# A change to a kernel

A Trainium2 kernel in Tile. Each change is traced through the code before it is run; then its result is given, and at the end why.

## The inputs

The reference program's inputs, by name, type and shape:

~~~text
x: float32 [2708, 512]
adj: float32 [2708, 2708]
L0_gnn_W: float32 [512, 512]
L0_gnn_b: float32 [512]
L2_gnn_W_sa: float32 [512, 512]
L2_gnn_a_sa: float32 [1, 1024]
L2_gnn_W_gcnb: float32 [512, 512]
L2_gnn_b_gcnb: float32 [512]
L2_gnn_Wa: float32 [1, 1024]
L2_gnn_ba: float32 [1]
L2_gnn_Wb: float32 [1, 1024]
L2_gnn_bb: float32 [1]
L3_gnn_weight: float32 [512, 512]
~~~

## The kernel

This version passes the check below. Parts that the changes do not touch are left out, as marked.

~~~python
from contextlib import ExitStack, contextmanager
import concourse.bass as bass
import concourse.tile as tile
from concourse import mybir
from concourse.masks import make_identity
from concourse._compat import with_exitstack
F32 = mybir.dt.float32
F32R = mybir.dt.float32r
BF16 = mybir.dt.bfloat16
F16 = mybir.dt.float16
I32 = mybir.dt.int32
AF = mybir.ActivationFunctionType
ALU = mybir.AluOpType
AX = mybir.AxisListType
PSUM = bass.MemoryType.PSUM
DRAM = bass.MemoryType.DRAM
P = 128
LN_EPS = 1e-5
HEAD_EPS = 1e-12
SUM_EPS = 1e-5
SLOPE = 0.01
MASKED = 1e30
WHOLE128 = 1.5 * 2.0**30
ROOM = (0, 9, 8, 7, 7, 6, 6, 6, 5, 5, 5, 5, 5, 4, 4, 4, 4, 4, 4, 4, 4, 1)
DIRECT = {1: (0, 1), 2: (0,), 3: (0,), 5: (0,), 8: (0,), 9: (0,),
          13: (0,), 14: (0,), 15: (0,), 16: (0,), 17: (0,)}
GROUPS = (
    (1,), (2, 3), (4, 5, 6), (7, 8, 9), (10, 11, 12), (13, 14, 15), (16, 17, 18), (19, 20), (21,),
)
WHOLE3 = 5
AHEAD3 = 5
FETCHES3 = 3
def over_partitions(row: bass.AP, n: int):
    return bass.AP(tensor=row.tensor, offset=row.offset, ap=[[0, P], [1, n]])
@with_exitstack
def dense_layers(
    ctx: ExitStack,
    tc: tile.TileContext,
    x: bass.AP,
    adj: bass.AP,
    adj_t: bass.AP,
    w0_t: bass.AP,
    b0: bass.AP,
    w_sa: bass.AP,
    a_sa: bass.AP,
    w_gcnb: bass.AP,
    b_gcnb: bass.AP,
    wa: bass.AP,
    ba: bass.AP,
    wb: bass.AP,
    bb: bass.AP,
    w3_t: bass.AP,
    out: bass.AP,
):
    nc = tc.nc
    N, D = x.shape
    KC = D // P
    NB = -(-N // P)
    W = 2 * P
    NG = -(-N // W)
    CH = 3
    NFULL = N // P
    AHEAD = 6
    PREP = 2
    def rows(b: int) -> int:
        return min(P, N - b * P)
    def width(g: int) -> int:
        return min(W, N - g * W)
    def blocks(g: int):
        return [b for b in (2 * g, 2 * g + 1) if b < NB]
    parts = [(j, min(CH, NFULL - j), P) for j in range(0, NFULL, CH)]
    if N % P:
        parts.append((NFULL, 1, N % P))
    NPART = len(parts)
    PER_LAYER = NG * NPART
    const = ctx.enter_context(tc.tile_pool(name="const", bufs=1))
    feat = ctx.enter_context(tc.tile_pool(name="feat", bufs=1))
    fa_ctx = ctx.enter_context(ExitStack())
    stream = ctx.enter_context(tc.tile_pool(name="stream", bufs=AHEAD + 1))
    work = ctx.enter_context(tc.tile_pool(name="work", bufs=2))
    small = ctx.enter_context(tc.tile_pool(name="small", bufs=4))
    ps_mm = ctx.enter_context(tc.tile_pool(name="ps_mm", bufs=6, space=PSUM))
    ps_sm = ctx.enter_context(tc.tile_pool(name="ps_sm", bufs=2, space=PSUM))
    fb = [feat.tile([P, D], F32, tag=f"fb{b}", name=f"fb{b}") for b in range(NB)]
    fc = [feat.tile([P, D], F32, tag=f"fc{b}", name=f"fc{b}") for b in range(NB)]
    fa_pool = fa_ctx.enter_context(tc.tile_pool(name="feat_a", bufs=1))
    fa = [fa_pool.tile([P, D], F32, tag=f"fa{b}", name=f"fa{b}") for b in range(NB)]
    ident = const.tile([P, P], F32, name="ident")
    make_identity(nc, ident)
    ident_b = const.tile([P, P], BF16, name="ident_b")
    nc.vector.tensor_copy(ident_b, ident)
    ones = const.tile([P, 1], F32, name="ones")
    nc.vector.memset(ones, 1.0)
    half = const.tile([P, NB], F32, name="half")
    nc.vector.memset(half, 0.5)
    neg_half = const.tile([P, 1], F32, name="neg_half")
    nc.vector.memset(neg_half, -0.5)
    b0_row = const.tile([P, D], F32, name="b0_row")
    nc.scalar.dma_start(b0_row, over_partitions(b0, D))
    bg_row = const.tile([P, D], F32, name="bg_row")
    nc.scalar.dma_start(bg_row, over_partitions(b_gcnb, D))
    ba_col = const.tile([P, 1], F32, name="ba_col")
    nc.scalar.dma_start(ba_col, over_partitions(ba, 1))
    bb_col = const.tile([P, 1], F32, name="bb_col")
    nc.scalar.dma_start(bb_col, over_partitions(bb, 1))
    row_sum = const.tile([P, NB], F32, name="row_sum")
    row_cnt = const.tile([P, NB], F32, name="row_cnt")
    dinv = const.tile([P, NB], F32, name="dinv")
    head = const.tile([P, NB], F32, name="head")
    rdeg = const.tile([P, NB], F32, name="rdeg")
    nc.vector.memset(row_sum, 1.0)
    nc.vector.memset(row_cnt, 1.0)
    cols = const.tile([P, NB, 6], F32, name="cols")
    nc.vector.memset(cols, 1.0)
    chunk_of = {}
    issued = [0]
    def load_until(k: int):
        while issued[0] <= min(k, 4 * PER_LAYER - 1):
            i = issued[0]
            g, part = divmod(i % PER_LAYER, NPART)
            j0, nj, r = parts[part]
            w = width(g)
            t = stream.tile([P, CH, W], F32, tag="adj", name=f"adj{i}")
            nc.sync.dma_start(
                t[:r, :nj, :w],
                adj_t[j0 * P : j0 * P + (nj - 1) * P + r, g * W : g * W + w].rearrange(
                    "(j p) i -> p j i", p=r
                ),
            )
            chunk_of[i] = t
            issued[0] += 1
    def run_layer(layer: int, products, prep, finish):
        base = layer * PER_LAYER
        ready = {}
        acc = {}
        for k in range(PER_LAYER):
            for q in range(k, min(k + PREP, PER_LAYER - 1) + 1):
                if q not in ready:
                    load_until(base + q + (AHEAD - PREP))
                    ready[q] = prep(*divmod(q, NPART), chunk_of.pop(base + q))
            g, part = divmod(k, NPART)
            operands = ready.pop(k)
            if part == 0:
                acc = {
                    b: [ps_mm.tile([P, D], F32, tag="mm", name=f"l{layer}_{n}_{b}") for n in products]
                    for b in blocks(g)
                }
            j0, nj, r = parts[part]
            for jj in range(nj):
                j = j0 + jj
                for ib, b in enumerate(blocks(g)):
                    m = rows(b)
                    for ps, terms in zip(acc[b], operands):
                        for n, (lhs, rhs) in enumerate(terms):
                            nc.tensor.matmul(
                                ps[:m, :],
                                lhs[:r, jj, ib * P : ib * P + m],
                                rhs[j][:r, :],
                                start=(j == 0 and n == 0),
                                stop=(j == NB - 1 and n == len(terms) - 1),
                            )
            if part == NPART - 1:
                for b in blocks(g):
                    finish(b, *acc[b])
    def transposed(pool, src, b: int, dt, eye, name: str):
        m = rows(b)
        ps = ps_sm.tile([P, KC, P], dt, tag="sm", name=f"{name}p{b}")
        for k in range(KC):
            nc.tensor.transpose(ps[:, k, :m], src[:m, k * P : (k + 1) * P], eye[:m, :m])
        t = pool.tile([P, KC, P], dt, tag=name, name=f"{name}{b}", bufs=2)
        nc.scalar.copy(t[:, :, :m], ps[:, :, :m])
        return t
    def project(xt, b: int, weight, name: str):
        m = rows(b)
        ps = ps_mm.tile([P, D], F32, tag="mm", name=f"{name}{b}")
        for k in range(KC):
            nc.tensor.matmul(
                ps[:m, :], xt[:, k, :m], weight[:, k, :], start=(k == 0), stop=(k == KC - 1)
            )
        return ps
    def as_row(dst, src, name: str):
        for b0_ in range(0, NB, KC):
            ps = ps_sm.tile([P, KC * P], F32, tag="sm", name=f"{name}{b0_}")
            n = 0
            for b in range(b0_, min(b0_ + KC, NB)):
                m = rows(b)
                nc.tensor.transpose(
                    ps[:, n : n + m], src(b)[:m].to_broadcast([m, P]), ident[:m, :m]
                )
                n += m
            nc.scalar.copy(dst[:, b0_ * P : b0_ * P + n], ps[:, :n])
    def layernorm(dst, t, m: int, name: str):
        st = small.tile([P, 6], F32, tag="st", name=f"st_{name}")
        nc.vector.bn_stats(st[:m], t[:m])
        mv = small.tile([P, 2], F32, tag="mv", name=f"mv_{name}")
        nc.vector.bn_aggr(mv[:m], st[:m])
        rs = small.tile([P, 1], F32, tag="rs", name=f"rs_{name}")
        nc.vector.tensor_scalar(rs[:m], mv[:m, 1:2], LN_EPS, None, op0=ALU.add)
        nc.gpsimd.tensor_tensor(rs[:m], rs[:m], neg_half[:m], op=ALU.pow)
        nc.vector.tensor_scalar(
            dst[:m], t[:m], mv[:m, 0:1], rs[:m], op0=ALU.subtract, op1=ALU.mult
        )
    def weights(dst, src):
        nc.scalar.dma_start(dst, src.rearrange("(k p) o -> p k o", p=P))
    with tc.tile_pool(name="pre0", bufs=1) as pre:
        w0 = pre.tile([P, KC, D], F32, name="w0")
        weights(w0, w0_t)
        for b in range(NB):
            m = rows(b)
            nc.scalar.dma_start(fb[b][:m], x[b * P : b * P + m, :])
            ar = pre.tile([P, N], F32, tag="arow", name=f"arow{b}", bufs=2)
            nc.sync.dma_start(ar[:m], adj[b * P : b * P + m, :])
            xt = transposed(pre, fb[b], b, F32, ident, "xt0_")
            ps = project(xt, b, w0, "y0_")
            nc.scalar.activation(ar[:m], ar[:m], AF.Copy, accum_out=row_sum[:m, b : b + 1])
            nc.vector.tensor_scalar(
                ar[:m], ar[:m], 0.0, 0.0, op0=ALU.is_gt, op1=ALU.add,
                accum_out=row_cnt[:m, b : b + 1],
            )
            dc = dinv[:m, b : b + 1]
            nc.vector.tensor_scalar(dc, row_sum[:m, b : b + 1], 1.0, None, op0=ALU.add)
            nc.gpsimd.tensor_tensor(dc, dc, neg_half[:m], op=ALU.pow)
            nc.vector.tensor_scalar(fc[b][:m], ps[:m], dc, None, op0=ALU.mult)
            nc.vector.tensor_tensor(fb[b][:m], fb[b][:m], b0_row[:m], op=ALU.add)
        nc.gpsimd.tensor_tensor(head, row_cnt, half, op=ALU.pow)
        nc.vector.tensor_scalar(head, head, HEAD_EPS, None, op0=ALU.max)
        nc.vector.reciprocal(head, head)
        nc.vector.tensor_tensor(rdeg, row_cnt, head, op=ALU.mult)
        nc.vector.tensor_tensor(rdeg, rdeg, row_sum, op=ALU.add)
        nc.vector.reciprocal(rdeg, rdeg)
    def finish0(b, ps):
        m = rows(b)
        t = work.tile([P, D], F32, tag="t", name=f"t0_{b}")
        nc.vector.tensor_tensor(t[:m], ps[:m], fc[b][:m], op=ALU.add)
        nc.vector.scalar_tensor_tensor(
            t[:m], t[:m], dinv[:m, b : b + 1], fb[b][:m], op0=ALU.mult, op1=ALU.add
        )
        layernorm(fa[b], t, m, f"0_{b}")
    run_layer(0, ["y"], lambda g, part, a: [[(a, fc)]], finish0)
    with tc.tile_pool(name="l1", bufs=1) as l1:
        head_row = l1.tile([P, N], F32, name="head_row")
        as_row(head_row, lambda b: head[:, b : b + 1], "head_")
        def prep1(g, part, a):
            j0, nj, r = parts[part]
            w = width(g)
            inc = l1.tile([P, CH, W], F32, tag="inc", name=f"inc{g}_{part}", bufs=PREP + 2)
            row = head_row[:r, None, g * W : g * W + w].to_broadcast([r, nj, w])
            av = a[:r, :nj, :w]
            nc.vector.scalar_tensor_tensor(
                inc[:r, :nj, :w], av, 0.0, row, op0=ALU.is_gt, op1=ALU.mult
            )
            nc.vector.tensor_tensor(inc[:r, :nj, :w], inc[:r, :nj, :w], av, op=ALU.add)
            return [[(inc, fa)]]
        def finish1(b, ps):
            m = rows(b)
            t = work.tile([P, D], F32, tag="t", name=f"t1_{b}")
            nc.vector.scalar_tensor_tensor(
                t[:m], ps[:m], rdeg[:m, b : b + 1], fa[b][:m], op0=ALU.mult, op1=ALU.add
            )
            layernorm(fb[b], t, m, f"1_{b}")
        run_layer(1, ["e"], prep1, finish1)
    with tc.tile_pool(name="l2", bufs=1) as l2:
        sl_row = l2.tile([P, N], F32, name="sl_row")
        with tc.tile_pool(name="pre2", bufs=1) as pre:
            wsa = pre.tile([P, KC, D], F32, name="wsa")
            weights(wsa, w_sa)
            wg = pre.tile([P, KC, D], F32, name="wg")
            weights(wg, w_gcnb)
            a_rows = pre.tile([P, 2 * D], F32, name="a_rows")
            nc.scalar.dma_start(a_rows, over_partitions(a_sa, 2 * D))
            vrows = pre.tile([4 * KC, P], F32, name="vrows")
            nc.scalar.dma_start(vrows[: 2 * KC], wa.rearrange("o (c q) -> (o c) q", q=P))
            nc.scalar.dma_start(vrows[2 * KC :], wb.rearrange("o (c q) -> (o c) q", q=P))
            vec = pre.tile([P, 6, KC], F32, name="vec")
            pv = ps_sm.tile([P, KC * P], F32, tag="sm", name="pv")
            nc.tensor.transpose(pv[:, : 4 * KC], vrows, ident[: 4 * KC, : 4 * KC])
            nc.vector.tensor_copy(vec[:, 0:4, :].rearrange("p t k -> p (t k)"), pv[:, : 4 * KC])
            for s in range(2):
                for k in range(KC):
                    scr = work.tile([P, D], F32, tag="t", name=f"scr{s}_{k}")
# ... lines 281 to 284 left out
            for b in range(NB):
# ... lines 286 to 289 left out
                pc = ps_sm.tile([P, KC * P], F32, tag="sm", name=f"pc{b}")
# ... lines 291 to 300 left out
        with tc.tile_pool(name="main2", bufs=2) as main:
            sums = {}
            def prep2(g, part, a):
# ... lines 304 to 306 left out
                if part == 0:
                    sums[g] = [
                        main.tile([P, W], F32, tag=f"sum_{n}", name=f"sum_{n}{g}") for n in "eab"
                    ]
                se, sa, sb = sums[g]
                z = main.tile([P, CH, W], F32, tag="z", name=f"z{g}_{part}", bufs=2)
# ... lines 313 to 319 left out
                e = main.tile([P, CH, W], F32, tag="e", name=f"e{g}_{part}", bufs=PREP + 2)
# ... lines 321 to 339 left out
            def finish2(b, p_b, p_a):
                m = rows(b)
                g, ib = divmod(b, 2)
                pc = ps_sm.tile([P, KC * P], F32, tag="sm", name=f"ps2_{b}")
# ... lines 344 to 347 left out
                att = small.tile([P, 4], F32, tag="att", name=f"att{b}")
# ... lines 349 to 355 left out
                t = work.tile([P, D], F32, tag="t", name=f"t2_{b}")
# ... lines 357 to 368 left out
    l3 = ctx.enter_context(tc.tile_pool(name="l3", bufs=1))
    xw = [l3.tile([P, D], F32R, tag=f"xw{b}", name=f"xw{b}") for b in range(NB)]
    with tc.tile_pool(name="pre3", bufs=1) as pre:
        bw = pre.tile([P, KC, D], BF16, name="bw")
        for k in range(KC):
            w3 = pre.tile([P, D], F32, tag="w3", name=f"w3_{k}")
            nc.scalar.dma_start(w3, w3_t[k * P : (k + 1) * P, :])
            neg = pre.tile([P, D], F32, tag="neg", name=f"neg{k}")
# ... lines 377 to 380 left out
        for b in range(NB):
            m = rows(b)
            bx = pre.tile([P, D], BF16, tag="bx", name=f"bx{b}", bufs=2)
# ... lines 384 to 387 left out
    def prep3(g, part, a):
        j0, nj, r = parts[part]
        w = width(g)
        av = a[:r, :nj, :w]
        hi = l3.tile([P, CH, W], F32R, tag="hi", name=f"hi{g}_{part}", bufs=PREP + 2)
        lo = l3.tile([P, CH, W], F32R, tag="lo", name=f"lo{g}_{part}", bufs=PREP + 2)
        nc.scalar.copy(hi[:r, :nj, :w], av)
        nc.vector.tensor_tensor(
            lo[:r, :nj, :w], av, hi[:r, :nj, :w].bitcast(F32), op=ALU.subtract
        )
        return [[(lo, xw), (hi, xw)]]
    def finish3(b, ps):
        m = rows(b)
        t = work.tile([P, D], F32, tag="t", name=f"t3_{b}")
        nc.vector.scalar_tensor_tensor(
            t[:m], ps[:m], 0.0, fb[b][:m], op0=ALU.max, op1=ALU.add
        )
        o = work.tile([P, D], F32, tag="o", name=f"o{b}")
        layernorm(o, t, m, f"3_{b}")
        nc.scalar.dma_start(out[b * P : b * P + m, :], o[:m])
    run_layer(3, ["o"], prep3, finish3)
@with_exitstack
def sparse_layers(ctx, tc, x, adj, adj_t, w0_t, b0, w_sa, a_sa, w_gcnb, b_gcnb, wa, ba, wb, bb, w3_t,
                  out, over):
    nc = tc.nc
    N, D = x.shape
    KC = D // P
    NB = -(-N // P)
    PAD = N
    FW = D + 4
    def rows(b: int) -> int:
        return min(P, N - b * P)
    def direct(b: int):
        return tuple(range(NB)) if b == 0 else DIRECT.get(b, ())
    def tiles(b: int) -> int:
        return len(direct(b)) + ROOM[b]
    const = ctx.enter_context(tc.tile_pool(name="s_const", bufs=1))
    feat = ctx.enter_context(tc.tile_pool(name="s_feat", bufs=1))
    small = ctx.enter_context(tc.tile_pool(name="s_small", bufs=4))
    dram = ctx.enter_context(tc.tile_pool(name="s_dram", bufs=1, space=DRAM))
    f = [feat.tile([P, FW], F32, tag=f"f{b}", name=f"f{b}") for b in range(NB)]
    f0_other = feat.tile([P, FW], F32, tag="f0_other", name="f0_other")
    first = [f[0], f0_other]
    packed = [feat.tile([P, NB, P], F32, tag="a0", name="a0")] + [
        feat.tile([P, tiles(b), rows(b)], F32, tag=f"a{b}", name=f"a{b}") for b in range(1, NB)
    ]
    index_of = {
        g[0]: const.tile([P, sum(ROOM[b] for b in g)], I32, tag=f"i{g[0]}", name=f"i{g[0]}")
# ... lines 436 to 441 left out
    y_rows = dram.tile([PAD + P, D], F32, tag="y_rows", name="y_rows")
    x1_rows = dram.tile([PAD + P, D], F32, tag="x1_rows", name="x1_rows")
    x2_rows = dram.tile([PAD + P, FW], F32, tag="x2_rows", name="x2_rows")
    xw_rows = dram.tile([PAD + P, D], F16, tag="xw_rows", name="xw_rows")
    ident = const.tile([P, P], F32, name="s_ident")
    make_identity(nc, ident)
    ones = const.tile([P, 1], F32, name="s_ones")
    nc.vector.memset(ones, 1.0)
    ones_b = const.tile([P, 1], BF16, name="s_ones_b")
    nc.vector.memset(ones_b, 1.0)
    neg_half = const.tile([P, 1], F32, name="s_neg_half")
    nc.vector.memset(neg_half, -0.5)
    row_sum = const.tile([P, NB], F32, name="s_row_sum")
    nc.vector.memset(row_sum, 1.0)
    dinv = const.tile([P, NB], F32, name="s_dinv")
    rdeg = const.tile([P, NB], F32, name="s_rdeg")
    found = const.tile([P, NB], F32, name="s_found")
    nc.vector.memset(found, 0.0)
    dia = const.tile([P, NB], F32, name="s_dia")
    dia_own = const.tile([P, NB], F32, name="s_dia_own")
    nc.vector.memset(dia_own, 0.0)
    dia_pos = const.tile([P, NB], F32, name="s_dia_pos")
    own0 = const.tile([P, NB], F32, name="s_own0")
    own1 = const.tile([P, NB], F32, name="s_own1")
    head0_row = const.tile([P, P], F32, name="s_head0_row")
    vl_row = const.tile([P, D], F32, name="s_vl_row")
    for t in (*f, f0_other):
        nc.vector.memset(t[:, D + 1 :], 0.0)
    def own_by_itself(b: int) -> bool:
        return b not in direct(b)
    def gathered(pool, dst_w: int, src, b: int, i: int, dtype=F32):
        t = pool.tile([P, FW if dst_w > D else D], dtype, tag="xg", name=f"xg{b}_{i}")
        nc.gpsimd.indirect_dma_start(
            out=t[:, :dst_w], out_offset=None, in_=src[:, :],
            in_offset=bass.IndirectOffsetOnAxis(ap=index[b][:, i : i + 1], axis=0),
        )
        return t
    @contextmanager
    def in_order():
# ... lines 481 to 485 left out
        for i in traced[start:]:
            if i.engine in ahead:
                tc.add_manual_dep(
# ... lines 489 to 495 left out
    def rsqrt_of(dst, v, m: int, n: int, name: str):
        r = small.tile([P, 2, 4], F32, tag="rsqs", name=f"rsqs_{name}")
        r0, r1 = r[:m, 0, :n], r[:m, 1, :n]
        nc.scalar.activation(r0, v, AF.Sqrt)
        newton(dst, v, r0, r1, n)
    def newton(dst, v, r0, r1, n: int):
        nc.vector.reciprocal(r0, r0)
        if n == 1:
            nc.vector.scalar_tensor_tensor(r1, r0, v, r0, op0=ALU.mult, op1=ALU.mult)
        else:
            nc.vector.tensor_tensor(r1, r0, v, op=ALU.mult)
            nc.vector.tensor_tensor(r1, r1, r0, op=ALU.mult)
        nc.vector.tensor_scalar(r1, r1, -0.5, 1.5, op0=ALU.mult, op1=ALU.add)
        nc.vector.tensor_tensor(dst, r0, r1, op=ALU.mult)
    def layernorm(dst, t, m: int, name: str, on_pool: bool = False, on_act: bool = False):
        st = small.tile([P, 6], F32, tag="st", name=f"st_{name}")
        nc.vector.bn_stats(st[:m], t[:m])
        mv = small.tile([P, 2], F32, tag="mv", name=f"mv_{name}")
        nc.vector.bn_aggr(mv[:m], st[:m])
        rs = small.tile([P, 2], F32, tag="rs", name=f"rs_{name}")
# ... lines 516 to 531 left out
    ps_mm = l01_ps.enter_context(tc.tile_pool(name="s_ps_mm", bufs=2, reuse_waits="tile", space=PSUM))
    l0_ps = ctx.enter_context(ExitStack())
    ps_t = l0_ps.enter_context(
        tc.tile_pool(name="s_ps_t", bufs=1, side="right", reuse_waits="tile", space=PSUM)
    )
    ps_s = l0_ps.enter_context(
        tc.tile_pool(name="s_ps_s", bufs=1, side="right", reuse_waits="tile", space=PSUM)
    )
    l01 = ctx.enter_context(ExitStack())
    heads = l01.enter_context(tc.tile_pool(name="s_heads", bufs=1, reuse_waits="tile"))
    head_row = heads.tile([P, N], F32, name="s_head_row")
    with tc.tile_pool(name="s_pre", bufs=1) as pre:
        TM = max(ROOM)
        TS = max(sum(ROOM[b] for b in g) for g in GROUPS)
        GM = max(len(g) for g in GROUPS)
        NT = NB + 3
        CUT = (NB // 2) * P
        arows = {}
        row_sums = pre.tile([P, NB, 2], F32, name="s_row_sums")
        def place_of_x(b: int):
            return f[b] if b else first[1]
        def load(b: int):
            m = rows(b)
            arows[b] = []
            for c0, c1 in ((0, CUT), (CUT, N)):
                ar = pre.tile([P, CUT], F32, tag="arow", name=f"arow{b}_{c0}", bufs=4)
                nc.sync.dma_start(ar[:m, : c1 - c0], adj[b * P : b * P + m, c0:c1])
                arows[b].append(ar[:m, : c1 - c0])
        def load_x(b: int):
            m = rows(b)
            nc.sync.dma_start(place_of_x(b)[:m, :D], x[b * P : b * P + m, :])
            nc.sync.dma_start(packed[0][:m, b, :], adj_t[b * P : b * P + m, 0:P])
# ... lines 564 to 567 left out
        w0 = pre.tile([P, KC, D], F32, name="s_w0")
        nc.scalar.dma_start(w0, w0_t.rearrange("(k p) o -> p k o", p=P))
        zero = pre.tile([P, D], F32, tag="y", name="s_zero", bufs=3)[:, :P]
# ... lines 571 to 577 left out
        masked = pre.tile([P, FW - D], F32, name="s_masked")
# ... lines 579 to 582 left out
        tri = pre.tile([P, P], F32, name="s_tri")
# ... lines 584 to 588 left out
        step = pre.tile([P, P], BF16, name="s_step")
# ... lines 590 to 593 left out
        off_dia = pre.tile([P, P], BF16, name="s_off_dia")
        nc.vector.tensor_scalar(off_dia, ident, 0.0, None, op0=ALU.is_equal)
        slot = pre.tile([P, TM * P], mybir.dt.int16, name="s_slot")
        nc.gpsimd.iota(slot, pattern=[[1, TM * P]], base=0, channel_multiplier=0)
        turn_i = pre.tile([P, TM], I32, name="s_turn_i")
        nc.gpsimd.iota(turn_i, pattern=[[P, TM]], base=1, channel_multiplier=1)
        order = pre.tile([P, TM], F32, name="s_order")
        nc.vector.tensor_copy(order, turn_i)
        start_i = pre.tile([P, NB], I32, name="s_start_i")
        nc.gpsimd.iota(start_i, pattern=[[P, NB]], base=-PAD, channel_multiplier=0)
        start = pre.tile([P, NB], F32, name="s_start")
        nc.vector.tensor_copy(start, start_i)
        lane_i = pre.tile([P, GM], I32, name="s_lane_i")
        nc.gpsimd.iota(lane_i, pattern=[[0, GM]], base=0, channel_multiplier=1)
        lane = pre.tile([P, GM], BF16, name="s_lane")
        nc.vector.tensor_copy(lane, lane_i)
        keep = pre.tile([P, GM, NB], BF16, name="s_keep")
        nc.vector.memset(keep, 1.0)
        nc.vector.memset(keep[:, :, 0:1], 0.0)
        def sum_rows(b: int):
            m = rows(b)
            for h, ar in enumerate(arows[b]):
                unused = pre.tile([P, CUT], mybir.dt.uint8, tag="unused", name=f"unused{b}_{h}", bufs=1)
                nc.scalar.activation(
                    unused[:m, : ar.shape[1]], ar, AF.Copy, accum_out=row_sums[:m, b, h : h + 1]
                )
        def degree(b: int):
            m = rows(b)
            deg = small.tile([P, 1], F32, tag="deg", name=f"deg{b}")
            nc.vector.scalar_tensor_tensor(
                deg[:m], row_sums[:m, b, 0:1], 1.0, row_sums[:m, b, 1:2], op0=ALU.add, op1=ALU.add
            )
            degree_of[b] = deg
        degree_of = {}
        def root(b: int):
            m = rows(b)
            deg = degree_of[b]
            root_ = small.tile([P, 2], F32, tag="root", name=f"root{b}")
            nc.scalar.activation(root_[:m, 0:1], deg[:m], AF.Sqrt)
            degree_of[b] = (deg, root_)
        def inverse_root(b: int):
            m = rows(b)
            deg, root_ = degree_of.pop(b)
            newton(dinv[:m, b : b + 1], deg[:m], root_[:m, 0:1], root_[:m, 1:2], 1)
        search = {}
        group_of = {b: g for g in GROUPS for b in g}
        def mark(b: int):
# ... lines 641 to 643 left out
            if i == 0:
                find = ps_s.tile([P, D], F32, tag="find", name=f"find{b}", bufs=2)
# ... lines 646 to 651 left out
            mask = pre.tile([P, NB * P], BF16, tag="mask", name=f"mask{b}", bufs=2)
            nc.vector.memset(mask[:, N:], 0.0)
            for ar, c0 in zip(arows[b], (0, CUT)):
# ... lines 655 to 658 left out
                if own_by_itself(b) and 0 <= own < ar.shape[1]:
# ... lines 660 to 663 left out
                    scr = small.tile([P, P], F32, tag="dia", name=f"dia{b}", bufs=1)
# ... lines 665 to 675 left out
        def own_diagonal(b: int):
            if own_by_itself(b):
                g, m = group_of[b], rows(b)
                nc.vector.scalar_tensor_tensor(
                    dia_own[:m, b : b + 1], search[g]["hits"][:m, g.index(b), b : b + 1], 0.0,
                    dia[:m, b : b + 1], op0=ALU.is_equal, op1=ALU.mult,
                )
        def count(g):
            b0_, G = g[0], len(g)
            hit = small.tile([P, GM, NB], BF16, tag="hit", name=f"hit{b0_}")
            nc.vector.tensor_scalar(hit[:, :G], search[g]["hits"], 0.0, None, op0=ALU.is_gt)
            turn = small.tile([P, GM, NB], F32, tag="turn", name=f"turn{b0_}")
# ... lines 688 to 693 left out
            table = small.tile([P, GM, NT], BF16, tag="table", name=f"table{b0_}")
# ... lines 695 to 697 left out
        def count_partitions(g):
            b0_, G = g[0], len(g)
            nc.tensor.matmul(
                search[g]["before"], tri, found[:, b0_ : b0_ + G], start=True, stop=True
            )
        def steps_of(g):
            b0_, G = g[0], len(g)
            table, diff = search[g]["table"], search[g]["diff"]
            base = small.tile([P, 2, GM], F32, tag="base", name=f"base{b0_}")
            nc.vector.tensor_copy(base[:, 0, :G], search[g]["before"])
# ... lines 708 to 718 left out
        def look_up(g):
            b0_, G = g[0], len(g)
            base, diff = search[g]["base"], search[g]["diff"]
            steps = small.tile([P, GM, NT], BF16, tag="steps", name=f"steps{b0_}")
            nc.scalar.copy(steps[:, :G], diff.rearrange("p (g c) -> p g c", g=G))
            looked = ps_s.tile([P, D], F32, tag="looked", name=f"looked{b0_}", bufs=1)
            T = sum(ROOM[b] for b in g)
            lv = looked[:, : T * NT].rearrange("p (t c) -> p t c", t=T)
            after = pre.tile([P, TS * P], BF16, tag="after", name=f"after{b0_}", bufs=1)
# ... lines 728 to 740 left out
        def keep_looked(g):
            T = sum(ROOM[b] for b in g)
            look = pre.tile([P, TS, NT], F32, tag="look", name=f"look{g[0]}", bufs=2)
            nc.scalar.copy(look[:, :T], search[g]["looked"])
            search[g]["look"] = look
        def list_nodes(g):
            b0_ = g[0]
            T = sum(ROOM[b] for b in g)
            look = search.pop(g)["look"]
            own = small.tile([P, TS], F32, tag="turns", name=f"turns{b0_}")
# ... lines 751 to 770 left out
            row_at = small.tile([P, TS], I32, tag="row_at", name=f"row_at{b0_}")
# ... lines 772 to 785 left out
        def fetch(n: int):
            for b, t, row in to_fetch[:n]:
                nc.gpsimd.indirect_dma_start(
                    out=packed[b][:, t + len(direct(b)), :], out_offset=None, in_=adj_t,
                    in_offset=bass.IndirectOffsetOnAxis(ap=row, axis=0), element_offset=b * P,
                )
            del to_fetch[:n]
        sum0 = ps_mm.tile([P, D], F32, tag="sum0", name="l0_0", bufs=1)
        summed = []
        x_t, y_of = {}, {}
        def transpose_x(b: int):
            m = rows(b)
            xr = place_of_x(b)
            pt = ps_t.tile([P, KC, P], F32, tag="t", name=f"pt0_{b}")
            for k in range(KC):
                nc.tensor.transpose(pt[:, k, :m], xr[:m, k * P : (k + 1) * P], ident[:m, :m])
            x_t[b] = pt
        def keep_transposed(b: int):
            m = rows(b)
            pt = x_t[b]
            xt = pre.tile([P, KC, P], F32, tag="xt", name=f"xt0_{b}", bufs=2)
            nc.scalar.copy(xt[:, :, :m], pt[:, :, :m])
            x_t[b] = xt
        def project0(b: int):
            m = rows(b)
            xt = x_t.pop(b)
            ps = ps_mm.tile([P, D], F32, tag="mm", name=f"y{b}")
            for k in range(KC):
                nc.tensor.matmul(
                    ps[:m], xt[:, k, :m], w0[:, k, :], start=(k == 0), stop=(k == KC - 1)
                )
            y_of[b] = ps
        def scale0(b: int):
            m = rows(b)
            ps = y_of[b]
            y = f[0] if b == 0 else pre.tile([P, D], F32, tag="y", name=f"yt{b}", bufs=3)
            nc.scalar.activation(y[:m, :D], ps[:m], AF.Copy, scale=dinv[:m, b : b + 1])
            nc.scalar.dma_start(y_rows[b * P : b * P + m, :], y[:m, :D])
            y_of[b] = y
        def fold(b: int):
            m = rows(b)
            y, xr = y_of[b], place_of_x(b)
            nc.vector.scalar_tensor_tensor(
                own0[:m, b : b + 1], dia_own[:m, b : b + 1], 1.0, dinv[:m, b : b + 1],
                op0=ALU.add, op1=ALU.mult,
            )
            nc.vector.tensor_tensor(xr[:m, :D], xr[:m, :D], b0_row[:m], op=ALU.add)
            nc.vector.scalar_tensor_tensor(
                xr[:m, :D], y[:m, :D], own0[:m, b : b + 1], xr[:m, :D], op0=ALU.mult, op1=ALU.add
            )
        def grow0(b: int):
            y, m = y_of.pop(b), rows(b)
            nc.tensor.matmul(
                sum0, packed[0][:m, b, :], y[:m, :D], start=(not summed),
                stop=(len(summed) == NB - 1),
            )
            summed.append(b)
        def add_row_sums(g):
            b0_, n, m = g[0], len(g), rows(g[0])
            nc.vector.tensor_tensor(
                row_sum[:m, b0_ : b0_ + n], row_sums[:m, b0_ : b0_ + n, 0],
                row_sums[:m, b0_ : b0_ + n, 1], op=ALU.add,
            )
        counts_of = {}
        def count_positive(g, pool):
            b0_, G, m = g[0], len(g), rows(g[0])
            hr = ps_s.tile([P, D], F32, tag="find", name=f"hr{b0_}", bufs=2)
# ... lines 853 to 858 left out
            for k, b in enumerate(g):
                n, nd = tiles(b), len(direct(b))
                valid = small.tile([P, TM], BF16, tag="valid", name=f"valid{b}")
                nc.vector.tensor_scalar(valid[:, : ROOM[b]], index[b], PAD, None, op0=ALU.is_lt)
                pos = pool.tile([P, max(ROOM) + 2, P], BF16, tag="pos", name=f"pos{b}", bufs=1)
# ... lines 864 to 870 left out
        def head_steps(g):
            b0_, G, m = g[0], len(g), rows(g[0])
            at = slice(b0_, b0_ + G)
            hd = small.tile([P, 3, GM], F32, tag="hd", name=f"hd{b0_}")
            h0, h1, cv = (hd[:m, c, :G] for c in range(3))
            r = small.tile([P, 2, GM], F32, tag="root", name=f"root_h{b0_}")
            r0, r1 = r[:m, 0, :G], r[:m, 1, :G]
            def counts():
                add_row_sums(g)
                if g == (0,):
                    nc.vector.tensor_tensor(cv, counts0[:, 0:1], counts0[:, 1:2], op=ALU.add)
                else:
                    nc.vector.tensor_tensor(
                        cv, counts_of[g][:m, D - GM : D - GM + G], dia_pos[:m, at], op=ALU.add
                    )
                nc.vector.tensor_scalar(h1, cv, HEAD_EPS**2, None, op0=ALU.max)
            def roots():
                nc.scalar.activation(r0, h1, AF.Sqrt)
            def shares():
                newton(h0, h1, r0, r1, G)
                nc.vector.tensor_tensor(h1, cv, h0, op=ALU.mult)
                nc.vector.tensor_tensor(h1, h1, row_sum[:m, at], op=ALU.add)
                nc.vector.reciprocal(rdeg[:m, at], h1)
                if g == (0,):
                    counts_of[g] = ps_s.tile([P, D], F32, tag="find", name="hr0", bufs=2)
                    return
                nc.vector.tensor_tensor(own1[:m, at], h0, dia_pos[:m, at], op=ALU.mult)
                nc.vector.tensor_tensor(own1[:m, at], own1[:m, at], dia_own[:m, at], op=ALU.add)
                nc.vector.tensor_tensor(own1[:m, at], own1[:m, at], rdeg[:m, at], op=ALU.mult)
                nc.vector.tensor_scalar(own1[:m, at], own1[:m, at], 1.0, None, op0=ALU.add)
            def spread():
                hr = counts_of[g]
                for k in range(G):
                    nc.tensor.transpose(
                        hr[:, k * m : (k + 1) * m], hd[:m, 0, k : k + 1].to_broadcast([m, P]),
                        ident[:m, :m],
                    )
            def keep_heads():
                hr = counts_of.pop(g)
                dst = head0_row if g == (0,) else head_row[:, b0_ * P : b0_ * P + G * m]
                nc.scalar.copy(dst, hr[:, : G * m])
            return [counts, roots, shares, spread, keep_heads]
        counts0 = small.tile([P, 2], F32, tag="counts", name="counts0", bufs=1)
        def count_block0():
            for h, ar in enumerate(arows.pop(0)):
                nc.vector.tensor_scalar(
                    ar, ar, 0.0, 0.0, op0=ALU.is_gt, op1=ALU.add, accum_out=counts0[:, h : h + 1]
                )
        last_at = {g: arrival.index(g[-1]) for g in GROUPS}
        NTURN = len(arrival)
        def came(at: int):
            return arrival[at] if 0 <= at < NTURN else None
        def each(action, at: int):
            if 0 <= at < NTURN:
                action(arrival[at])
        def turn(at: int):
            step_of = {at - last_at[g]: g for g in GROUPS}
            def chain(action, since: int):
                if since in step_of:
                    action(step_of[since])
# ... lines 931 to 957 left out
        room = pre.tile([1, NB], F32, name="s_room")
        for b in range(NB):
            nc.vector.memset(room[:, b : b + 1], float(P * ROOM[b]))
        tot = ps_s.tile([P, D], F32, tag="find", name="tot", bufs=2)
        nc.tensor.matmul(tot[0:1, :NB], ones, found, start=True, stop=True)
        n_over = pre.tile([1, 1], F32, name="s_n_over")
# ... lines 964 to 966 left out
    work = ctx.enter_context(tc.tile_pool(name="s_work", bufs=2, side="right", reuse_waits="tile"))
    w2 = ctx.enter_context(ExitStack())
    wp = w2.enter_context(tc.tile_pool(name="s_w2", bufs=1, side="right", reuse_waits="tile"))
    wsa = wp.tile([P, KC, D], F32, name="s_wsa")
    bw = wp.tile([P, KC, D], BF16, name="s_bw")
    vr_row = wp.tile([P, D], F32, name="s_vr_row")
    sequence = [0, 1, NB - 1, *range(2, NB - 1)]
    def features(b: int, i: int, old0):
        j = direct(b)[i]
        return f[j] if j else old0
    sum1 = ps_mm.tile([P, D], F32, tag="sum1", name="l1_0", bufs=1)
    with tc.tile_pool(name="s_l0", bufs=10, reuse_waits="tile") as lp:
        a_row = lp.tile([P, 2, D], F32, tag="a_row", name="s_a_row", bufs=1)
        vec = lp.tile([P, 2, KC], F32, tag="vec", name="s_vec", bufs=1)
        def attention_loads():
            nc.scalar.dma_start(wsa, w_sa.rearrange("(k p) o -> p k o", p=P))
            for s in range(2):
                nc.scalar.dma_start(
                    a_row[:, s, :], over_partitions(a_sa[0, s * D : (s + 1) * D], D)
                )
        def attention_columns(s: int):
            for k in range(KC):
                scr = lp.tile([P, D], F32, tag="scr", name=f"scr{s}_{k}", bufs=1)
                nc.vector.scalar_tensor_tensor(
                    scr, wsa[:, k, :], 1.0, a_row[:, s, :], op0=ALU.mult, op1=ALU.mult,
                    accum_out=vec[:, s, k : k + 1],
                )
        def attention_rows():
            for s, row in enumerate((vl_row, vr_row)):
                pv = ps_t.tile([P, KC, P], F32, tag="t", name=f"pv{s}")
                for k in range(KC):
                    nc.tensor.transpose(
                        pv[:, k, :], vec[:, s, k : k + 1].to_broadcast([P, P]), ident
                    )
                nc.scalar.copy(row.rearrange("p (k i) -> p k i", i=P), pv)
        def signs(k: int):
            w3 = work.tile([P, D], F32, tag="xb", name=f"s_w3_{k}")
            nc.scalar.dma_start(w3, w3_t[k * P : (k + 1) * P, :])
            neg = lp.tile([P, D], F32, tag="scr", name=f"s_neg{k}", bufs=1)
            nc.vector.tensor_scalar(neg, w3, 0.0, None, op0=ALU.is_lt)
            nc.vector.scalar_tensor_tensor(
                bw[:, k, :], w3, 0.0, neg, op0=ALU.is_gt, op1=ALU.subtract
            )
        nc.vector.memset(own1[:, 0:1], 1.0)
        grown1 = []
        def grow1(j: int):
            r = rows(j)
            inc = lp.tile([P, P], F32, tag="inc0", name=f"inc0_{j}", bufs=2)
# ... lines 1015 to 1030 left out
        def several(*actions):
            def act():
                for a in actions:
                    a()
            return act
# ... lines 1036 to 1045 left out
        for at, b in enumerate(sequence):
            m = rows(b)
            if b:
# ... lines 1049 to 1052 left out
                for i, j in enumerate(direct(b)):
                    if j == b:
                        own = lp.tile([P, D], F32, tag="own", name=f"y_own{b}", bufs=1)
# ... lines 1056 to 1060 left out
                ps = ps_mm.tile([P, D], F32, tag="mm", name=f"l0_{b}")
# ... lines 1062 to 1070 left out
            t = work.tile([P, D], F32, tag="t", name=f"t0_{b}")
# ... lines 1072 to 1082 left out
    wp2 = w2.enter_context(tc.tile_pool(name="s_w22", bufs=1, side="right", reuse_waits="tile"))
    vrows = wp2.tile([2 * KC, P], F32, name="s_vrows")
    nc.scalar.dma_start(vrows[:KC], wa[0, :D].rearrange("(c q) -> c q", q=P))
    nc.scalar.dma_start(vrows[KC:], wb[0, :D].rearrange("(c q) -> c q", q=P))
    bab = wp2.tile([P, 2], F32, name="s_bab")
    nc.scalar.dma_start(bab[:, 0:1], over_partitions(ba, 1))
    nc.scalar.dma_start(bab[:, 1:2], over_partitions(bb, 1))
    own_row = wp2.tile([P, 2, D], F32, name="s_own_row")
    nc.scalar.dma_start(own_row[:, 0, :], over_partitions(wa[0, D:], D))
    nc.scalar.dma_start(own_row[:, 1, :], over_partitions(wb[0, D:], D))
    bg_row = wp2.tile([P, D], F32, name="s_bg_row")
    nc.scalar.dma_start(bg_row, over_partitions(b_gcnb, D))
    wg = wp2.tile([P, KC, D], F32, name="s_wg")
    nc.scalar.dma_start(wg, w_gcnb.rearrange("(k p) o -> p k o", p=P))
    wab = wp2.tile([P, 2, KC], F32, name="s_wab")
    l2_ps = ctx.enter_context(ExitStack())
    ps_acc = l2_ps.enter_context(
        tc.tile_pool(name="s_ps_acc", bufs=2, side="right", reuse_waits="tile", space=PSUM)
    )
    state = {}
    def old_new(b: int):
        return (f[b], f[b]) if b else (first[0], first[1])
    def open_block(b: int, pool, ps_pool, tag: str):
        m = rows(b)
        old, _ = old_new(b)
        own = small.tile([P, 5], F32, tag="own", name=f"own{b}")
        for c, row in enumerate((vl_row, own_row[:, 0, :], own_row[:, 1, :])):
            scr = work.tile([P, D], F32, tag="xb", name=f"scr2_{b}_{c}")
# ... lines 1111 to 1115 left out
        slp = ps_pool.tile([P, KC * P], F32, tag=tag, name=f"slp{b}")
        nc.tensor.transpose(slp[:, :m], own[:m, 0:1].to_broadcast([m, P]), ident[:m, :m])
        sl = pool.tile([P, P], F32, tag="sl", name=f"sl{b}")
        nc.vector.tensor_copy(sl[:, :m], slp[:, :m])
        esum = pool.tile([P, P], F32, tag="esum", name=f"esum{b}")
        state[b] = {"own": own, "sl": sl, "esum": esum, "src": {}, "ae": {}, "parts": []}
    def weights_of(ev, av, sl, a, scores, name: str):
        n = len(scores)
        for i, score in enumerate(scores):
            nc.scalar.activation(ev[:, i, :], sl, AF.Identity, bias=score)
        nc.vector.scalar_tensor_tensor(ev, ev, SLOPE, ev, op0=ALU.mult, op1=ALU.max)
        nc.vector.tensor_scalar(av, a, 0.0, MASKED, op0=ALU.is_equal, op1=ALU.mult)
        nc.vector.tensor_tensor(ev, ev, av, op=ALU.add)
        nc.scalar.activation(ev, ev, AF.Exp, scale=-1.0)
    def add_products(b: int, src, ae, r: int, is_first: bool, is_last: bool):
        m = rows(b)
        acc = state[b]["acc"]
        for k in range(KC):
            nc.tensor.matmul(
                acc[:, k, :].rearrange("p (h i) -> p h i", h=2)[:, :, :m],
                src[:r, k * P : (k + 1) * P], ae[:r, :, :m],
                start=(is_first and k % 2 == 0), stop=(is_last and k % 2 == 1),
            )
    def finish1(b: int, ps):
        m = rows(b)
        old, new = (f[b], f[b]) if b else (first[1], first[0])
        t = work.tile([P, D], F32, tag="t", name=f"t1_{b}")
# ... lines 1143 to 1152 left out
    with tc.tile_pool(name="s_l1", bufs=8, reuse_waits="tile") as lp:
        pv = ps_mm.tile([P, D], F32, tag="mm", name="pv2")
        nc.tensor.transpose(pv[:, : 2 * KC], vrows, ident[: 2 * KC, : 2 * KC])
        nc.vector.tensor_copy(wab.rearrange("p t k -> p (t k)"), pv[:, : 2 * KC])
        def grow2(j: int, n: int):
            r = rows(j)
            st = state[0]
            ae = lp.tile([P, 2, P], F32, tag="ae0", name=f"ae0_{j}", bufs=2)
# ... lines 1161 to 1172 left out
        for at, b in enumerate(sequence):
            m = rows(b)
            if b:
# ... lines 1176 to 1178 left out
                ps = ps_mm.tile([P, D], F32, tag="mm", name=f"l1_{b}")
                for i0 in range(0, len(src), 4):
                    n = min(4, len(src) - i0)
                    a = packed[b][:, i0 : i0 + n, :]
                    inc = lp.tile([P, 4, P], F32, tag="inc", name=f"inc{b}_{i0}", bufs=3)
# ... lines 1184 to 1197 left out
            if at == 1:
                open_block(0, wp2, ps_mm, "mm")
                state[0]["acc"] = ps_acc.tile([P, KC, 2 * P], F32, tag="acc", name="acc0")
# ... lines 1201 to 1204 left out
    xw0 = feat.tile([P, D], F32R, tag="xw0", name="xw0")
    with tc.tile_pool(name="s_l2o", bufs=1, reuse_waits="tile") as op, \
            tc.tile_pool(name="s_l2", bufs=2, reuse_waits="tile") as lp, \
            tc.tile_pool(name="s_ps_pr", bufs=2, reuse_waits="tile", space=PSUM) as ps_pr, \
            tc.tile_pool(name="s_ps_s2", bufs=2, reuse_waits="tile", space=PSUM) as ps_s2:
        ident_b = op.tile([P, P], BF16, name="s_ident_b")
        nc.vector.tensor_copy(ident_b, ident)
        CH = 3
        def parts_of_sums(b: int):
            runs = [(i, min(CH, tiles(b) - i)) for i in range(0, tiles(b), CH)]
            return ([None] if own_by_itself(b) else []) + runs
        def prepare(b: int, c: int):
# ... lines 1217 to 1220 left out
            if run is None:
                own = st["own"]
                ae = lp.tile([P, 2, P], F32, tag="aeo", name=f"aeo{b}", bufs=2)
# ... lines 1224 to 1249 left out
            ae = lp.tile([P, CH, 2, P], F32, tag="ae", name=f"ae{b}_{i0}", bufs=3)
# ... lines 1251 to 1263 left out
            else:
                part = lp.tile([P, P], F32, tag="part", name=f"part{b}_{i0}")
# ... lines 1266 to 1270 left out
        def gathered_2(b: int, t: int):
            g = lp.tile([P, FW], F32, tag="xg", name=f"xg2_{b}_{t}", bufs=7)
            nc.gpsimd.indirect_dma_start(
                out=g, out_offset=None, in_=x2_rows[:, :],
                in_offset=bass.IndirectOffsetOnAxis(ap=index[b][:, t : t + 1], axis=0),
            )
            return g
        def accumulate(b: int, c: int):
            m = rows(b)
            st = state[b]
            if c == 0:
                st["acc"] = ps_acc.tile([P, KC, 2 * P], F32, tag="acc", name=f"acc{b}")
# ... lines 1283 to 1292 left out
        def project2(b: int):
# ... lines 1294 to 1296 left out
            pt = op.tile([P, KC, 2, P], F32, tag="pt", name=f"pt2_{b}", bufs=1)
# ... lines 1298 to 1302 left out
            pc = ps_s2.tile([P, KC * P], F32, tag="sm", name=f"pc{b}")
# ... lines 1304 to 1308 left out
            ph = ps_pr.tile([P, D], F32, tag="pr", name=f"ph{b}")
            pg = ps_pr.tile([P, D], F32, tag="pr", name=f"pg{b}")
# ... lines 1311 to 1316 left out
        def finish2(b: int):
# ... lines 1318 to 1321 left out
            att = small.tile([P, 4], F32, tag="att", name=f"att{b}")
# ... lines 1323 to 1330 left out
            t = work.tile([P, D], F32, tag="t", name=f"t2_{b}")
# ... lines 1332 to 1343 left out
            bx = op.tile([P, D], BF16, tag="bx", name=f"bx{b}", bufs=2)
            nc.vector.tensor_scalar(bx[:m], new[:m, :D], 0.0, None, op0=ALU.is_gt)
            st["bx"] = bx
        def sign_product(b: int):
            m = rows(b)
            bx = state.pop(b)["bx"]
            tb = ps_s2.tile([P, KC, P], BF16, tag="sm", name=f"tb{b}")
            for k in range(KC):
                nc.tensor.transpose(tb[:, k, :m], bx[:m, k * P : (k + 1) * P], ident_b[:m, :m])
            xt = op.tile([P, KC, P], BF16, tag="xt3", name=f"xt3_{b}", bufs=2)
            nc.scalar.copy(xt[:, :, :m], tb[:, :, :m])
            px = ps_pr.tile([P, D], F32, tag="pr", name=f"px{b}")
# ... lines 1356 to 1361 left out
            xw = op.tile([P, D], F16, tag="xw", name=f"xw{b}", bufs=2)
# ... lines 1363 to 1365 left out
        def open_and_list(b: int):
            open_block(b, lp, ps_s2, "sm")
            state[b]["parts"] = parts_of_sums(b)
# ... lines 1369 to 1371 left out
        for at, b in enumerate(order2):
# ... lines 1373 to 1396 left out
    with tc.tile_pool(name="s_l3", bufs=11, reuse_waits="tile") as lp, \
            tc.tile_pool(name="s_ps_w", bufs=1, reuse_waits="tile", space=PSUM) as ps_w, \
            tc.tile_pool(name="s_ps_3", bufs=3, reuse_waits="tile", space=PSUM) as ps_3:
        W3 = WHOLE3 * P
        CH3 = 4
        PW = max(CH3 * P, W3)
        def halves_of(a, r: int, w: int, name: str):
            p = lp.tile([P, 2, PW], F32R, tag="parts", name=f"p{name}", bufs=4)
            low, high = p[:r, 0, :w], p[:r, 1, :w]
            nc.scalar.copy(high, a)
            nc.vector.tensor_tensor(low, a, high.bitcast(F32), op=ALU.subtract)
            return p
        turn = [0]
        def widened(t, r: int, name: str):
            g = lp.tile([P, D], F32R, tag="wide", name=f"w{name}", bufs=4)
            turn[0] += 1
            if turn[0] % 3 == 0:
                nc.vector.tensor_copy(g[:r], t[:r])
            else:
                nc.scalar.copy(g[:r], t[:r])
            return g
        moments = []
        def finish3(b: int, ps, more: bool):
# ... lines 1420 to 1422 left out
            t = work.tile([P, D], F32, tag=("t", "xb")[k], name=f"t3_{b}")
# ... lines 1424 to 1426 left out
            st = small.tile([P, 6], F32, tag="st", name=f"st_3_{b}")
            nc.vector.bn_stats(st[:m], t[:m])
            mv = moments[0][2] if k else small.tile([P, 2, 2], F32, tag="mv3", name=f"mv_3_{b}")
# ... lines 1430 to 1434 left out
            rs = small.tile([P, 2, 2], F32, tag="rs3", name=f"rs_3_{b}")
# ... lines 1436 to 1449 left out
        def gather3(b: int):
            sources3[b] = [gathered(lp, D, xw_rows, b, t, F32R) for t in range(ROOM[b])]
        order3 = [NB - 1, *range(WHOLE3, NB - 1)]
        gather3(order3[0])
        gather3(order3[1])
        whole = [ps_w.tile([P, D], F32, tag=f"w{b}", name=f"l3_{b}") for b in range(WHOLE3)]
        def whole_tile(j: int):
            r = rows(j)
            if j:
                g = lp.tile([P, D], F16, tag="xs", name=f"xs{j}", bufs=4)
# ... lines 1460 to 1463 left out
            a = lp.tile([P, W3], F32, tag="aw", name=f"aw{j}", bufs=4)
            nc.sync.dma_start(a[:r], adj_t[j * P : j * P + r, :W3])
            p = halves_of(a[:r], r, W3, f"w{j}")
            for b in range(WHOLE3):
                for h in range(2):
                    nc.tensor.matmul(
# ... lines 1470 to 1472 left out
        j = 0
        while j < AHEAD3:
            whole_tile(j)
            j += 1
        due = 0
        for at, b in enumerate(order3):
            m = rows(b)
            xo = lp.tile([P, D], F16, tag="xo", name=f"xo{b}", bufs=3)
# ... lines 1481 to 1485 left out
            ps = ps_3.tile([P, D], F32, tag="mm", name=f"l3_{b}")
            dp = lp.tile([P, 2, P], F32R, tag="dp", name=f"dp{b}", bufs=2)
# ... lines 1488 to 1512 left out
            if j == NB and whole and len(moments) == 1:
                finish3(WHOLE3 - len(whole), whole.pop(0), False)
            due += ROOM[b]
            while j < NB and due >= FETCHES3:
                whole_tile(j)
                j += 1
                due -= FETCHES3
@with_exitstack
def kernel_body(
# ... lines 1522 to 1538 left out
):
    nc = tc.nc
    args = (x, adj, adj_t, w0_t, b0, w_sa, a_sa, w_gcnb, b_gcnb, wa, ba, wb, bb, w3_t, out)
    flag = ctx.enter_context(tc.tile_pool(name="flag", bufs=1))
    over = flag.tile([1, 1], I32, name="over")
# ... lines 1544 to 1550 left out
):
# ... lines 1552 to 1572 left out
    for name, a in given.items():
        a = np.ascontiguousarray(a)
        arrays[f"in_{name}_dram"] = a
        args.append(
            nc.dram_tensor(
# ... lines 1578 to 1580 left out
    args.append(nc.dram_tensor("out_dram", x.shape, F32, kind="ExternalOutput").ap())
# ... lines 1582 to 1586 left out
~~~

## The check

Each version is built for the chip and then run in the instruction-level simulator with its race detector on. The run must end, and the outputs must be finite and agree with the reference within bounds. A version can fail by a data race, a semaphore race, a deadlock, NaN or inf, wrong values, a read of memory that it has not written, or a refusal by the build. The simulator fills memory that was never written with NaN and refuses most reads of bytes that still belong to an earlier tile. Tile gives a tile its slot at its first write; tiles of one tag take their slots in the order in which the code first writes them, while other ready work may be reordered; a deadlock over slots is found when the kernel is built.

## Change 1, to the kernel above

~~~diff
--- before.py
+++ after.py
@@ -27,9 +27,9 @@
 GROUPS = (
     (1,), (2, 3), (4, 5, 6), (7, 8, 9), (10, 11, 12), (13, 14, 15), (16, 17, 18), (19, 20), (21,),
 )
-WHOLE3 = 5
+WHOLE3 = 4
 AHEAD3 = 5
-FETCHES3 = 3
+FETCHES3 = 4
 def over_partitions(row: bass.AP, n: int):
     return bass.AP(tensor=row.tensor, offset=row.offset, ap=[[0, P], [1, n]])
 @with_exitstack
~~~

### Trace

1. The hunk, line by line. `WHOLE3` 5 to 4: sets `W3`, `PW`, the length of `whole` (PSUM tags `w0..w3` in `s_ps_w`), the `range(WHOLE3)` in `whole_tile`, the columns of `aw`, the first argument of the whole-block `finish3`, and `order3`. `AHEAD3` stays 5. `FETCHES3` 3 to 4: the rate at which `whole_tile(j)` is called in the loop over `order3`. All uses printed are in the sparse layer 3.

2. Shapes and memory. `ROOM` has 22 entries, so the sparse path has NB = 22. `W3` = 512, and `PW = max(CH3 * P, W3)` = 512 (640 before). `parts` and `aw` tiles shrink, so SBUF use falls. PSUM: 4 `w` tags of one 2 KiB bank each plus `s_ps_3` with `bufs=3` gives 7 banks, where 5 + 3 = 8 were used. Space closes.

3. Can block 4 be treated as a listed block? `order3 = [NB - 1, *range(WHOLE3, NB - 1)]` is now [21, 4, 5, ..., 20], 18 entries. `DIRECT` has no key 4, so `direct(4)` = () and `tiles(4)` = 7. `packed[4]` has 7 tiles, and 4 is in the group (4, 5, 6), so its list is made with the others; layers 0 to 2 already use it. `gather3(4)` takes `index[4][:, t : t + 1]` for t = 0..6. Blocks 6 and 7 have the same form with 6 tiles. The `xg` tag has 11 slots; the first two calls take 1 + 7 = 8, which fits. The place of the later `gather3` calls is left out.

4. Who computes blocks 0..3? `whole_tile(j)` must run for j = 0..21 to complete their sums. Five run ahead, leaving 17. Each needs `due >= FETCHES3`, so 17 * 4 = 68 fetches must have been counted. `due += ROOM[b]` over `order3` accumulates as follows: b21: 1, b4: 8, b5: 14, b6: 20, b7: 26, b8: 31, b9: 36, b10: 41, b11: 46, b12: 51, b13: 55, b14: 59, b15: 63, b16: 67, b17: 71, b18: 75, b19: 79, b20: 83. At b16 (at = 13) 16 tiles have been issued and j = 21; at b17 (at = 14) the 17th goes and j = 22 = NB. All tiles are issued, so the sums themselves are complete.

5. Is there a turn left for each whole block to be finished? The only printed call is `if j == NB and whole and len(moments) == 1:` / `finish3(WHOLE3 - len(whole), whole.pop(0), False)`. It stands before `due += ROOM[b]`, so at = 14 still sees j = 21. Only at = 15, 16 and 17 can pass `j == NB`. An `if` pops once per turn, so at most three pops happen for four entries of `whole`.

6. Does the old arithmetic support this reading? Before, `order3` was [21, 5, ..., 20], 17 turns, with 17 * 3 = 51 fetches needed. The sums are 1, 7, 13, 19, 24, 29, 34, 39, 44, 48, 52: j reached 22 at the end of at = 10. Turns 11 to 16 remained, six for five blocks. If listed blocks pair among themselves through `moments`, a lone entry is present after even turns: turn 11 completes a pair, and turns 12, 13, 14, 15, 16 finish one whole block each. That is exactly five.

7. With the same pairing the new version has a lone entry after at = 14; at = 15 completes that pair and pops nothing; at = 16 and 17 pop blocks 0 and 1. Blocks 2 and 3 stay. The pairing lives in partly left out `finish3`, but the bound of step 5 does not need it: block 3 at least is never popped.

8. Could a tail after the loop do it? The print goes from `due -= FETCHES3` directly to `@with_exitstack` and `def kernel_body(`, with no gap marker. The unseen lines inside the loop (1481 to 1485 and 1488 to 1512) were compatible with exactly five pops through the printed call; nothing printed there drains `whole`.

9. Consequence. The output store belongs to `finish3`; rows 384..511 (block 3), and by the pairing also rows 256..383, get no store in the sparse path. The PSUM sums are simply left unread, which makes no wait and no cycle. The `out_dram` rows keep what they held, and memory never written is filled with NaN. No engine reads those bytes on the chip, so the first place to notice is the check that outputs are finite. Were the output buffer preset to finite values, the comparison would fail instead.

10. Weighing. Space, block 4's lists and the tile issue hold. The missing finishes are fixed when the kernel is traced and occur on every schedule. The forecast is NaN in the output rows of the unfinished whole blocks, with wrong finite values as the lesser alternative.

Verdict before the run: it produces NaN or inf (chance of passing: 4 in 100).

### Result

The version produced NaN or inf.

~~~text
output 0 (2708, 512): relative error nan (under 2e-2 is asked for); farthest at (256, 0): nan for -0.6508201360702515; 131072 of 1386496 elements are not finite
~~~

## Trying a fix

Steps 5 and 7 found it: (256, 0) is block 2's first row, and 131072 elements are 256 rows of 512, blocks 2 and 3. A repair must make `j == NB` one turn earlier; raising `AHEAD3` does so and keeps both changed constants.

~~~diff
--- before.py
+++ after.py
@@ -29,5 +29,5 @@
 )
 WHOLE3 = 4
-AHEAD3 = 5
+AHEAD3 = 6
 FETCHES3 = 4
 def over_partitions(row: bass.AP, n: int):
~~~

Sixteen tiles remain for the loop, needing 64 fetches; the count is 67 at at = 13. Turns 14 to 17 can then each finish one whole block, exactly four, if the pairing of step 6 holds. The sixth early tile only reuses the four `aw`, `parts`, `xs` and `wide` slots, as later tiles already do, so no space is added. The remaining risk is the left-out pairing code, though the last turn again ends with a whole block. Chance of passing: 92 in 100.

The patched version produced NaN or inf.

~~~text
output 0 (2708, 512): relative error nan (under 2e-2 is asked for); farthest at (256, 0): nan for -0.6508201360702515; 131072 of 1386496 elements are not finite
~~~

### A second try, on top of the first

The first try fell short: its cause, too few finishes, stands, but the parity from step 6 was wrong. `j == NB` first held at turn 15 in change 1 and at turn 14 in the first patch, yet both lost 131072 elements from (256, 0), blocks 2 and 3. So turn 14 popped nothing, and two of turns 15 to 17 popped. This fits a lone entry after odd turns and a flush at turn 17: likely block 21, with 20 rows, and the last listed block finish alone in left-out lines. The original agrees: turns 11 to 15 give five pops. Four pops before turn 17 need turns 13 to 16, so all tiles must be issued by turn 12, where 63 fetches are counted. With `AHEAD3` at 7, fifteen tiles need 60.

~~~diff
--- before.py
+++ after.py
@@ -29,5 +29,5 @@
 )
 WHOLE3 = 4
-AHEAD3 = 6
+AHEAD3 = 7
 FETCHES3 = 4
 def over_partitions(row: bass.AP, n: int):
~~~

The counts are 59 at turn 11 and 63 at turn 12, so the last of the fifteen tiles goes at turn 12 and turn 13 sees `j == NB`. Turns 13, 14, 15 and 16 then finish blocks 0 to 3, and turn 17 ends as the original's last turn did. The seventh early tile reuses the same slots and adds no space. The risk left is that the inferred pairing differs. Chance of passing: 93 in 100.

The patched version passed the check.

The pass confirms that j reaches NB early enough with `AHEAD3` at 7; the patched version was not run on a chip. It cures the fault and keeps both changed constants, giving up some interleaving: two more whole tiles are issued before the listed blocks. The first try's "A repair must make `j == NB` one turn earlier" is false: it took two. Its "though the last turn again ends with a whole block" is likely false too: by the parity that the runs fit, the original's last turn finished no whole block. Both tries guessed at the left-out pairing, and block 21's part in it stays likely.

## Why change 1 failed

Rule, from the code: `if j == NB and whole and len(moments) == 1:` finishes at most one whole block per turn, so the tiles must all be issued while enough eligible turns remain. In the first kernel `AHEAD3 = 5` and `FETCHES3 = 3` left turns 11 to 16 for five blocks. Nothing in the printed code drains `whole` after the loop.

On a chip (not run) the same stores are absent from the program, so those rows hold whatever was there: harm, by the code.

The trace in hindsight. The forecast was right, and step 5 decided it with the count of step 4. Step 7 named the right lost blocks but likely the wrong turns. By steps 6 and 7 a lone entry is present after even turns; then the first try would have finished all four blocks, and it lost the same two. The runs fit a lone entry after odd turns and none left at turn 17, so turns 15 and 16 likely popped. The five pops of step 6 fit either parity, so the passing kernel could not settle it. Step 8's reading of lines 1488 to 1512 agrees with the result. Step 9 left open NaN against preset finite values; the message settles NaN.

To carry over. When a change alters how many accumulators a loop must finish, or the pace that makes them ready, count the turns left after readiness, allow for any condition that skips turns, and compare with the entries still to be popped. Where that condition is not shown, leave room for either parity.
